# A change to a kernel

A Trainium2 kernel in raw Bass. Each change is traced through the code before it is run; then its result is given, and at the end why.

## The inputs

From the reference program:

~~~python
kernel_name = 'mk_vit_tower_cls_d2_tok_img1024_r4_108501'
~~~

The reference program's inputs, by name, type and shape:

~~~text
x: float32 [8, 1, 512, 256]
cls_tok: float32 [1, 1, 256]
L0_tok_w_qkv: float32 [768, 256]
L0_tok_b_qkv: float32 [768]
L0_tok_w_out: float32 [256, 256]
L0_tok_b_out: float32 [256]
L0_attn_W_alpha_w: float32 [256, 256]
L0_attn_W_alpha_b: float32 [256]
L0_attn_W_B_w: float32 [256, 256]
L0_attn_W_B_b: float32 [256]
L0_attn_W_C_w: float32 [256, 256]
L0_attn_W_C_b: float32 [256]
L0_attn_D_param: float32 [256]
L0_attn_ln_w: float32 [256]
L0_attn_ln_b: float32 [256]
L0_ffn_w1: float32 [1024, 256]
L0_ffn_conv_w: float32 [1024, 1, 3]
L0_ffn_conv_b: float32 [1024]
L0_ffn_w2: float32 [256, 1024]
L1_attn_W_in: float32 [1024, 256]
L1_attn_conv_w: float32 [512, 1, 4]
L1_attn_conv_b: float32 [512]
L1_attn_A_log: float32 [512, 16]
L1_attn_W_dt: float32 [512, 64]
L1_attn_b_dt: float32 [512]
L1_attn_W_B: float32 [16, 256]
L1_attn_W_C: float32 [16, 256]
L1_attn_W_out: float32 [256, 512]
L1_ffn_w_gate: float32 [1024, 256]
L1_ffn_w_up: float32 [1024, 256]
L1_ffn_w_down: float32 [256, 1024]
~~~

## The kernel

This version passes the check below. Parts that the changes do not touch are left out, as marked.

~~~python
# ... lines 1 to 3 stand in the diff
from concourse import mybir
F32 = mybir.dt.float32
BF16 = mybir.dt.bfloat16
ALU = mybir.AluOpType
ACT = mybir.ActivationFunctionType
AX_X = mybir.AxisListType.X
B, S, D = 8, 512, 256
T = S + 1
P = 128
KT = D // P
H, HD = 16, 16
HG = 4
NG = H // HG
QT = S // P
HID = 1024
HT = HID // P
DI, NS, DTR = 512, 16, 64
DT = DI // P
PAIR = 2
TURNS = B // PAIR
# ... lines 24 to 28 left out
BANK = 512
ROWS_MAX = 6 * HD
KROWS = ROWS_MAX + 2
Q_PARTS = (0, 0, 1, 0, 1, 2)
K_PARTS = (0, 1, 0, 2, 1, 0)
# ... lines 34 to 44 left out
DVE_TILES = 5
POOL_F = (1, 2, 4, 5, 7)
# ... lines 47 to 53 stand in the diff
    mine = [k for k in range(HT) if (k in shared) == (c in shared)]
    return p * len(mine) + mine.index(c) + 1
Q_STEPS = (3, 3, 4, 5)
QK_ORDER = ("q0", "k0", "q1", "k1")
QK_PLACE = (0, 2, 1, 3)
# ... lines 59 to 67 left out
def plan_fills():
    order = []
    def each(*names):
        for p in range(PAIR):
            order.extend((n, p) for n in names)
    def ln(q):
        each(f"mean{q}")
        each(f"var{q}")
    def quantiser(q):
        if q % 2:
            each(f"T{q}", f"I{q}", f"S{q}")
# ... lines 79 to 85 stand in the diff
        order.extend((None, None, ("v0", p), ("v1", p)))
    ln(0)
    each("a0", "a1", "u0", "u1")
    each("c0", "c1")
# ... lines 90 to 101 left out
    order.extend((f"d{c}", 1) for c in range(DT))
    order.extend((f"x{c}", 0) for c in range(DT))
    order.append(("first", 0))
    order.extend(IN_ORDER)
# ... lines 106 to 119 stand in the diff
LAG_ST, LAG_PV = 8, 10
M_TILE = 1
STEPS = HEADS + 5
O_STEP = LAG_PV + H + 3
# ... lines 124 to 147 left out
def plan_units():
    u = []
    for s in range(STEPS):
        for t in range(QT):
            if s < HEADS:
                u.append(("S", s, t))
            if t == M_TILE:
                u.extend(("M", m) for m, (h0, n) in enumerate(MAX_GROUPS) if s == h0 + n)
        if s in (O_STEP, O_STEP + 1):
            u.append(("O", 0, s - O_STEP))
# ... lines 158 to 163 stand in the diff
            return ctx.enter_context(nc.sbuf_tensor(name, shape, dt))
        signals = []
        def signal(name):
            signals.append(ctx.enter_context(nc.semaphore(name)))
            return signals[-1]
        wq = sb("wq", [P, KT, D]); wk = sb("wk", [P, KT, D]); wv = sb("wv", [P, KT, D])
# ... lines 170 to 172 left out
        w1 = sb("w1", [P, KT, HID], BF16); w2 = sb("w2", [P, HT, D], BF16)
# ... lines 174 to 196 left out
        onorm = sb("onorm", [P, NG, S])
        osb = sb("osb", [P, S]); lsum = sb("lsum", [P, S])
        negmax = sb("negmax", [P, 2, HG * QT])
        nm_rows = sb("nm_rows", [HG * QT, 2, P], BF16)
        bcp = sb("bcp", [96, PAIR, T + 1], BF16)
# ... lines 202 to 208 stand in the diff
            o = stacks[rows, h // HG, 0, h % HG:h % HG + n]
            return o if n > 1 else o[:, 0]
        def k_stack(rows, h, n=1):
            o = stacks[rows, h // HG, 1, h % HG:h % HG + n]
            return o if n > 1 else o[:, 0]
# ... lines 214 to 224 stand in the diff
                return big[:, o:o + HT * T].rearrange("p (c t) -> p c t", c=HT)
            return big[:, o:o + HT * (T + 1)].rearrange("p (c t) -> p c t", c=HT)[:, :, 1:T + 1]
        def padded(p, c):
            o = p * 2 * W8 + c * (T + 1)
# ... lines 229 to 278 left out
        def decay_pe(k):
            o = 6 * W4 + (1 + k % 2) * S
            return big[:, o:o + S]
        psum = ctx.enter_context(nc.psum_tensor("psum", [P, 8 * BANK], F32))
        def slot(name, p, rows=P):
# ... lines 284 to 289 stand in the diff
        def chunk(name, p, c):
            s, _ = FILLS[name, p]
            bank = psum[:, s * 2 * BANK:s * 2 * BANK + len(CHUNKS) * P].rearrange("p (c m) -> p c m", m=P)
# ... lines 293 to 313 left out
        turn_start = ctx.enter_context(nc.semaphore("turn_start"))
        pe_done, act_done, dve_done, pool_done = (
            ctx.enter_context(nc.semaphore(f"{n}_done")) for n in ("pe", "act", "dve", "pool"))
        weights_in = ctx.enter_context(nc.semaphore("weights_in"))
        raw_in = [ctx.enter_context(nc.semaphore(f"raw_in{n}")) for n in range(5)]
        qk_weights_in = ctx.enter_context(nc.semaphore("qk_weights_in"))
        wtot_full = ctx.enter_context(nc.semaphore("wtot_full"))
        setup_pool = ctx.enter_context(nc.semaphore("setup_pool"))
        setup_dve = ctx.enter_context(nc.semaphore("setup_dve"))
        setup_act = ctx.enter_context(nc.semaphore("setup_act"))
        stored = ctx.enter_context(nc.semaphore("stored"))
        x_in = [ctx.enter_context(nc.semaphore(f"x_in{p}")) for p in range(PAIR)]
        n_ln, n_q = 5 * PAIR, 4 * PAIR
# ... lines 327 to 332 stand in the diff
        pads = signal("pads")
        parts_stored = signal("parts_stored")
        stacked0 = [signal(f"stacked0{j}") for j in range(NG)]
# ... lines 336 to 354 left out
        affine = signal("affine")
# ... lines 356 to 364 left out
        q_scaled = signal("q_scaled")
        pool_scaled = signal("pool_scaled")
        q_first = signal("q_first")
        q_lifted = signal("q_lifted")
        q_ready = signal("q_ready")
# ... lines 370 to 375 left out
        f_silu = signal("f_silu")
# ... lines 377 to 422 left out
        prod_max = signal("prod_max")
# ... lines 424 to 430 stand in the diff
        n_qk = len(qk_weights) + 1
# ... lines 432 to 438 stand in the diff
        def col(name, k=0):
            return vec[:, VEC[name] + k:VEC[name] + k + 1]
        def q_of(q, p):
            return q * PAIR + p + 1
# ... lines 443 to 448 left out
        def q_inverse(q, p):
# ... lines 450 to 457 stand in the diff
            for q in range(4):
                readers[f"T{q}", p] = (token_max, 2 * q_of(q, p))
                readers[f"I{q}", p] = (rows_copied, 2 * q_of(q, p) - 1)
# ... lines 461 to 469 left out
            for c in range(HT):
# ... lines 471 to 474 left out
                readers[f"U{c}", p] = (prod, HT * p + c + 1)
            for c in range(DT):
                readers[f"x{c}", p] = (m_tap, 3 * (DT * p + c) + 3)
# ... lines 478 to 488 stand in the diff
            def load_x(turn, p):
# ... lines 490 to 530 stand in the diff
                def stack_quarter(j, dst, slots, t0):
                    for n, part in enumerate(slots):
                        sp.dma_start(dst(slice(HD * n, HD * n + HD), HG * j, HG),
                                     heads_of(part, 2 * t0 + j)).then_inc(stacked1[j], 16)
                def stack_max(m):
                    h0, n = MAX_GROUPS[m]
                    sp.wait_ge(unit_free, UNITS["M", m] + 1)
# ... lines 538 to 549 stand in the diff
                            sp.wait_ge(parts_stored, 16)
                        sp.wait_ge(st_full, 2 * HG * m)
# ... lines 552 to 561 stand in the diff
                for done in (pe_done, act_done, dve_done, pool_done):
                    sp.wait_ge(done, i + 1)
                if not last:
                    sp.nop(nofuse=True)
                    sp.sem_clear(signal_range)
                    sp.nop().then_inc(turn_start, 1)
            with sp.Fori(0, TURNS - 1) as i:
                turn(i, False)
            turn(TURNS - 1, True)
            sp.wait_ge(stored, 16 * B)
        @block.tensor
# ... lines 573 to 585 stand in the diff
                    slot_free(name, p)
                    o = slot(name, p, rows)
                    for a, b in ((0, SPLIT), (SPLIT, T)):
                        for n, (lhs, rhs) in enumerate(products):
                            mm = nc.tensor.matmul(o[:, a:b], lhs, rhs[:, a:b], start=(n == 0),
                                                  stop=(n == len(products) - 1))
                    mm.then_inc(full[FILLS[name, p][0]], 1)
# ... lines 593 to 598 left out
                def convolve(p, c):
                    slot_free(f"v{c}c", p)
                    o, f = slot(f"v{c}c", p), padded(p, c)
                    for a, b in ((0, SPLIT), (SPLIT, T)):
                        for k in range(3):
                            mm = nc.tensor.matmul(o[:, a:b], tap(c, k), f[:, a + k:b + k], start=(k == 0), stop=(k == 2))
# ... lines 605 to 619 left out
                def token_maxima(q, pairs=range(PAIR)):
# ... lines 621 to 627 stand in the diff
                        else:
                            pe.wait_ge(absmax_part, q_of(q, p))
                        slot_free(f"T{q}", p)
                        for c, (t0, n) in enumerate(CHUNKS):
                            mm = nc.tensor.transpose(chunk(f"T{q}", p, c)[0:n, :], mid1(p, 6)[:, t0:t0 + n], ident[:, :])
                        mm.then_inc(full[FILLS[f"T{q}", p][0]], 1)
                def token_rows(q, pairs=range(PAIR)):
                    for p in pairs:
                        if f"I{q}_{p}" in WARM:
                            warm(f"I{q}", p, WARM[f"I{q}_{p}"])
                        for name, which, step in (("I", 2, q_inverse(q, p)), ("S", 3, q_step(q, p, Q_STEPS[q]))):
# ... lines 639 to 641 left out
                            for c, (t0, n) in enumerate(CHUNKS):
                                mm = nc.tensor.matmul(o[:, t0:t0 + n], tok[0:n, p, which, c:c + 1].broadcast_to([n, P]),
                                                      ident[0:n, 0:n], start=True, stop=True)
                            mm.then_inc(full[FILLS[f"{name}{q}", p][0]], 1)
                def down_project(f, name, wt):
                    for p in range(PAIR):
                        for c in range(KT):
                            slot_free(f"{name}{c}", p)
                        for tiles in (range(DVE_TILES), range(DVE_TILES, HT)):
# ... lines 651 to 654 left out
                            for c in range(KT):
                                o = slot(f"{name}{c}", p)
                                for a, b in ((0, SPLIT), (SPLIT, T)):
                                    for k in tiles:
                                        mm = nc.tensor.matmul(o[:, a:b], wt[:, k, c * P:(c + 1) * P],
# ... lines 660 to 663 left out
                def heads_product(name, p):
                    slot_free(name, p)
                    wt, c = (wq if name[0] == "q" else wk), int(name[1])
                    for k in range(KT):
                        mm = nc.tensor.matmul(flat_slot(name, p), wt[:, k, c * P:(c + 1) * P], xin[:, p, k],
                                              start=(k == 0), stop=(k == KT - 1))
                    mm.then_inc(full[FILLS[name, p][0]], 1)
                def v_product(p, c):
                    slot_free(f"v{c}", p)
                    o = flat_slot(f"v{c}", p).rearrange("p (t e) -> p t e", t=2)
                    for t in range(2):
                        q0 = (2 * c + t) * P
                        for k in range(KT):
# ... lines 677 to 688 stand in the diff
                                                  k_stack(slice(0, ROWS_MAX), h % H), start=True, stop=True).then_inc(
                                                      unit_full, 1)
                def shifted(h, t):
# ... lines 692 to 699 left out
                    mm = nc.tensor.matmul(st_unit(v)[:, t % 2], k_stack(slice(0, KROWS), h % H)[:, t * P:(t + 1) * P],
# ... lines 701 to 703 left out
                def values(g, t):
# ... lines 705 to 708 left out
                    for j in range(HG):
                        mm = nc.tensor.matmul(pv_bank[32 * j:32 * j + 32, :], vaug[:, g // NG, t, HG * (g % NG) + j],
# ... lines 711 to 713 left out
                def project_group(p, c, g):
                    mm = nc.tensor.matmul(unit(("O", p, c)), wo[:, g, c * P:(c + 1) * P], normed(NG * p + g),
# ... lines 716 to 869 left out
                def project(o, p, c):
                    for k in range(DT):
                        mm = nc.tensor.matmul(o, wout[:, k, c * P:(c + 1) * P], mid4(p, 0)[:, k, 1:T],
# ... lines 873 to 930 left out
                for p in range(PAIR):
                    for n, name in enumerate(GU_ORDER):
                        for part, b in BETWEEN.get(2 * HT * p + n, ()):
                            if part[0] == "T":
                                token_maxima(int(part[1]), (b,))
                            elif part[0] == "I":
                                token_rows(int(part[1]), (b,))
                        if n == 0:
# ... lines 939 to 945 stand in the diff
                keep_busy(flat_slot("y0", 0), WARM_END)
# ... lines 947 to 969 stand in the diff
                return nc.scalar.activation(o, a, func, **kw)
            def load_ln_exp():
                nc.scalar.preload_act_table_set("natural_log_exp_and_others")
# ... lines 973 to 989 stand in the diff
                            wait_full(act, f"{name}{q}", p)
                            run(mid1(p, 8 + n), slot(f"{name}{q}", p), ACT.Copy).then_inc(rows_copied, 1)
                def round_last(q, p):
                    o, y = mid_bf(p, 5, HT)[:, DVE_TILES:], big8(p, 0)[:, DVE_TILES:]
                    act.wait_ge(pool_scaled, PAIR * (q // 2) + p + 1)
                    run(y, y, ACT.Identity, bias=round_bias[:, 0:1]).then_inc(q_lifted, 1)
                    act.wait_ge(q_lifted, PAIR * (q // 2) + p + 1)
                    run(o, y, ACT.Identity, bias=round_bias[:, 1:2]).then_inc(q_ready, 1)
# ... lines 998 to 1008 left out
                def rstd(n, name, row, **kw):
                    for p in range(PAIR):
                        wait_full(act, name, p)
                        run(mid1(p, row), slot(name, p), ACT.Ln, **kw).then_inc(ln_rstd, 1)
# ... lines 1013 to 1026 stand in the diff
                        act.wait_ge(pv_done, h // HG - 1)
                    run(probs[:, h // HG % 2, h % HG, 2 * u:2 * u + 2], st_unit(v), ACT.Exp,
                        scale=HD ** -0.5).then_inc(probs_ready, 1)
                def copy_outputs(r):
# ... lines 1031 to 1033 left out
                    run(osb[:, :], pv_bank, ACT.Copy).then_inc(o_copied, 1)
# ... lines 1035 to 1214 left out
                for s in range(PAIR * HT + 5):
# ... lines 1216 to 1220 left out
                    if s < PAIR * HT and c in POOL_G:
                        wait_full(act, f"G{c}", p)
                        run(big8(p, 0)[:, c], slot(f"G{c}", p), ACT.Copy).then_inc(g_copied, 1)
# ... lines 1224 to 1228 left out
                    if 0 <= p < PAIR:
                        act.wait_ge(prod, HT * p + c + 1)
                        if c >= 3:
# ... lines 1232 to 1252 stand in the diff
            def affine2(o, a, s1, s2, op0, op1=ALU.bypass):
                return V.tensor_scalar(o, a, s1, s2, op0, op1)
# ... lines 1255 to 1268 left out
            for n, raw in enumerate(raws):
                dve.wait_ge(raw_in[n], 16)
                V.tensor_reduce(wsum[:, n:n + 1], raw, AX_X, ALU.add, apply_absolute_value=True).then_inc(setup_dve, 1)
                done += 1
            dve.wait_ge(wtot_full, 1)
            affine2(wscale[:, :], wtot, 1.0 / HID, 1e-5, ALU.mult, ALU.max).then_inc(setup_dve, 1)
            done += 1
            dve.wait_ge(setup_dve, done)
# ... lines 1277 to 1288 stand in the diff
            assert done + 1 == SETUP_DVE
            dve.wait_ge(qk_weights_in, 16 * n_qk)
# ... lines 1291 to 1297 stand in the diff
                    xc = [big_un(p) if q == 3 else mid2(p, 0) for p in range(PAIR)]
                    for p in range(PAIR):
                        wait_full(dve, f"mean{q}", p)
                        V.tensor_tensor(xc[p], stream(p), over_channels(slot(f"mean{q}", p)),
                                        ALU.subtract).then_inc(ln_centered, 1)
# ... lines 1303 to 1351 left out
                def quantise(q, p, a, y, o):
                    dve.wait_ge(rows_copied, 2 * q_of(q, p) - 1)
                    V.tensor_tensor(y, a, over_channels(mid1(p, 8), KT), ALU.mult).then_inc(q_scaled, 1)
                    dve.wait_ge(q_scaled, q_of(q, p))
                    affine2(o, y, ROUND, ROUND, ALU.add, ALU.subtract).then_inc(q_ready, 1)
                def scale_tiles(q, p):
                    n = DVE_TILES
                    dve.wait_ge(rows_copied, 2 * q_of(q, p) - 1)
                    V.tensor_tensor(big8(p, 0)[:, 0:n], big8(p, 1)[:, 0:n], over_channels(mid1(p, 8), n),
                                    ALU.mult).then_inc(q_scaled, 1)
                def round_tiles(q, p):
                    n = DVE_TILES
# ... lines 1364 to 1371 stand in the diff
                            V.tensor_tensor(mid2(p, 2)[:, c], slot(f"{name}{c}", p), mid1(p, 9), ALU.mult).then_inc(
                                res_scaled, 1)
                        for c in range(KT):
# ... lines 1375 to 1394 stand in the diff
                                    flat_slot(f"v{c}", p).rearrange("p (t h e) -> p t h e", t=2, h=H),
                                    bv[:, :].rearrange("p (h e) -> p h e", h=H).unsqueeze(1).broadcast_to(
                                        [P, 2, H, HD]), ALU.add).then_inc(v_ready, 1)
# ... lines 1398 to 1403 left out
                    V.tensor_reduce(negmax[:, m % 2, k:k + 1], unit(("S", h, t)), AX_X, ALU.max,
                                    negate=True).then_inc(unit_free, 1)
# ... lines 1406 to 1434 left out
                for s in range(STEPS):
                    for t in range(QT):
                        if s < HEADS:
                            take_max(s, t)
                        if t == M_TILE:
                            for m, (h0, n) in enumerate(MAX_GROUPS):
# ... lines 1441 to 1447 stand in the diff
                        add_v(1, 1)
                    for r in range(NGRP):
                        if s == V_LAST[r] and r < DVE_NORM:
                            dve.wait_ge(o_copied, r + 1)
                            V.stream_shuffle(lsum[:, :], osb[:, :], mask=SUMS).then_inc(l_shuffled, 1)
# ... lines 1453 to 1679 left out
                for s in range(PAIR * HT + 6):
# ... lines 1681 to 1687 left out
                    if s < PAIR * HT and c not in POOL_G:
                        dve.wait_ge(rows_copied, 2 * q_of(2, p))
                        wait_full(dve, f"G{c}", p)
                        V.tensor_tensor(big8(p, 0)[:, c], slot(f"G{c}", p), mid1(p, 9), ALU.mult).then_inc(g_dve, 1)
# ... lines 1692 to 1699 left out
                        running_max(p, c)
# ... lines 1701 to 1711 stand in the diff
            G.memset(ident[:, :], 0.0).then_inc(setup_pool, 1)
            G.memset(sel[:, :], 0.0).then_inc(setup_pool, 1)
# ... lines 1714 to 1716 left out
            for c in range(3):
                pool.wait_ge(setup_pool, 3 + c)
                G.affine_select(out=sel[:, :], in_=sel[:, :], compare_op=ALU.not_equal, fill=1.0, base=-32 * c,
                                pattern=[[-1, 32]], channel_multiplier=1).then_inc(setup_pool, 1)
            pool.wait_ge(setup_dve, SETUP_DVE)
# ... lines 1722 to 1734 stand in the diff
                    G.tensor_tensor(lsum[:, :], lsum[:, :], r, ALU.mult).then_inc(o_steps, 1)
                    pool.wait_ge(o_steps, 3 * g + 1)
                    G.tensor_scalar(lsum[:, :], lsum[:, :], -1.0, 2.0, ALU.mult, ALU.add).then_inc(o_steps, 1)
                    G.tensor_tensor(r, osb[:, :], r, ALU.mult).then_inc(o_steps, 1)
                    pool.wait_ge(o_steps, 3 * g + 3)
                    G.tensor_tensor(r, r, lsum[:, :], ALU.mult).then_inc(o_normed, 1)
# ... lines 1741 to 1863 left out
~~~

## The check

Each version is built for the chip and then run in the instruction-level simulator with its race detector on. The run must end, and the outputs must be finite and agree with the reference within bounds. A version can fail by a data race, a semaphore race, a deadlock, NaN or inf, wrong values, a read of memory that it has not written, or a refusal by the build. The simulator fills memory that was never written with NaN and refuses most reads of bytes that still belong to an earlier tile.

## Change 1, to the kernel above

~~~diff
--- before.py
+++ after.py
@@ -1,3 +1,4 @@
+from collections import namedtuple
 from contextlib import ExitStack
 import numpy as np
 import concourse.bass as bass
@@ -47,7 +48,7 @@
 POOL_G = (0, 2, 3, 5, 6)
 PE_CONV = (1, 2, 4, 7)
 CONV_LAG = 3
-WARM = {"affine": 20, "T0": 12, "I1_0": 10, "T1_1": 14, "I1_1": 6, "LN3": 8, "T2": 4, "T3_1": 14, "I3_1": 6}
+WARM = {"affine": 20, "T0": 12, "I1_0": 10, "T1_1": 14, "I1_1": 6, "LN3": 8, "T2": 4}
 WARM_O = 4
 WARM_END = 8
 def tile_count(shared, p, c):
@@ -79,7 +80,6 @@
         else:
             each(f"T{q}")
             each(f"I{q}", f"S{q}")
-    order.extend((n, 0) for n in QK_ORDER)
     for a, b in (QK_ORDER[:2], QK_ORDER[2:]):
         order.extend((None, None, (a, 1), (b, 1)))
     for p in range(PAIR):
@@ -106,14 +106,14 @@
     while len(order) % 4 != 2:
         order.append(None)
     order.extend(TAIL_FILLS)
-    quantiser_end = [("T3", 1), ("I3", 1), ("S3", 1)]
-    order.extend(quantiser_end)
-    each("y0", "y1")
+    order.extend([("n0", 0), ("T3", 1), ("n1", 0), ("I3", 1), None, ("S3", 1), None, ("y0", 0), None, ("y1", 0), None, None,
+                  ("y0", 1), None, ("y1", 1)])
     return order
 FILLS = {}
 for _i, _f in enumerate(plan_fills()):
     if _f:
         FILLS[_f] = (_i % 4, sum(1 for _s, _ in FILLS.values() if _s == _i % 4))
+NEXT = [FILLS[f"n{c}", 0][0] for c in range(2)]
 NFILL = [sum(1 for s, _ in FILLS.values() if s == k) for k in range(4)]
 NGRP = PAIR * NG
 HEADS = PAIR * H
@@ -158,6 +158,7 @@
     u += [("O", 1, 0), ("O", 1, 1)]
     return u
 UNITS = {k: i for i, k in enumerate(plan_units())}
+Ahead = namedtuple("Ahead", "full high rest mid low stacked")
 def build(nc, x, w, scratch, out):
     with ExitStack() as ctx:
         def sb(name, shape, dt=F32):
@@ -202,7 +203,9 @@
         big = sb("big", [P, 2 * (2 * HT * T + 16)])
         mid = sb("mid", [P, PAIR * 4 * DT * T])
         probs = big[:, 0:2 * HG * QT * S].rearrange("p (b j k q) -> p b j k q", b=2, j=HG, k=QT)
-        qkf = big[:, 0:PAIR * 4 * S].rearrange("p (b t q) -> p b t q", b=PAIR, t=4)
+        qkf = big[:, 4 * S:2 * 4 * S].rearrange("p (t q) -> p t q", t=4)
+        W8 = HT * T + 8
+        rest0 = [osb[:, :], lsum[:, :]] + [big[:, W8 + 1 + n * S:W8 + 1 + (n + 1) * S] for n in range(2)]
         mb = mid[:, 0:H * S].bitcast(BF16)
         stacks = mb[:, 0:2 * H * S].rearrange("p (j s h q) -> p j s h q", j=NG, s=2, h=HG)
         def q_stack(rows, h, n=1):
@@ -214,11 +217,9 @@
         vaug = mid[:, H * S:H * S + PAIR * QT * H * 32].rearrange("p (b k h e) -> p b k h e", b=PAIR, k=QT, h=H)
         spare_v = [mid[:, H * S + n * S:H * S + n * S + S] for n in range(4)]
         osb2, lsum2 = spare_v[:2]
-        o_ = H * S + PAIR * QT * H * 32
         parts = [t[:, o:o + 3 * 2 * S].bitcast(BF16).rearrange("p (c t q) -> p c t q", c=3, t=4)
-                 for t, o in ((mid, o_), (big, HG * QT * S))]
-        xin = big[:, 2 * HG * QT * S - PAIR * KT * S:2 * HG * QT * S].rearrange("p (b k q) -> p b k q", b=PAIR, k=KT)
-        W8 = HT * T + 8
+                 for t, o in ((big, W8 + 1 + 2 * S), (big, 2 * W8))]
+        xin = onorm[:, :, :].rearrange("p (b k) q -> p b k q", b=PAIR)
         def big8(p, n):
             o = p * 2 * W8 + n * (W8 + 1)
             if n:
@@ -284,6 +285,9 @@
             s, _ = FILLS[name, p]
             o = s * 2 * BANK + BANK - SPLIT
             return psum[0:rows, o:o + T]
+        def ahead_bank(k):
+            o = (2 * NEXT[k // 2] + k % 2) * BANK
+            return psum[:, o:o + BANK]
         def flat_slot(name, p):
             s, _ = FILLS[name, p]
             return psum[:, s * 2 * BANK:s * 2 * BANK + BANK]
@@ -327,6 +331,8 @@
         full = [signal(f"slot{k}_full") for k in range(4)]
         qk_high = signal("qk_high")
         qk_rest = signal("qk_rest")
+        ahead = Ahead(*[signal(f"ahead_{n}") for n in Ahead._fields])
+        at_first = Ahead(*[ctx.enter_context(nc.semaphore(f"at_first_{n}")) for n in Ahead._fields])
         qk_mid = signal("qk_mid")
         qk_low = signal("qk_low")
         v_ready = signal("v_ready")
@@ -424,7 +430,7 @@
         half_max = signal("half_max")
         taps_ready = signal("taps_ready")
         raw_n = KT * HID
-        raws = [big[:, n * raw_n:(n + 1) * raw_n] for n in range(5)]
+        raws = [big[:, o:o + raw_n] for o in (0, raw_n, 2 * W8, 2 * W8 + raw_n, 2 * W8 + 2 * raw_n)]
         CLAMPED = [8 + 5 + 2 + n for n in (3, 5, 7, 9, 10)]
         raw_w = [(w1, "w1"), (w2, "w2"), (wg, "wg"), (wu, "wu"), (wd, "wd")]
         qk_weights = [(wq, "wq"), (wk, "wk")]
@@ -432,7 +438,7 @@
         plain = [(wv, "wv"), (wo, "wo"), (wa, "wa"), (wB, "wB"), (wC, "wC"), (wx, "wx"),
                  (wz, "wz"), (wbc, "wbc"), (wout, "wout")]
         n_plain = len(plain) + 2
-        wtot = psum[:, 7 * BANK:7 * BANK + 8]
+        wtot = psum[:, 2 * (1 - NEXT[0] % 2) * BANK:2 * (1 - NEXT[0] % 2) * BANK + 8]
         def heads_of(part, j):
             o = j % 2 * (P // 2)
             return scratch[part, j // 2, o:o + P // 2].rearrange("(d h) q -> d h q", d=HD)
@@ -450,8 +456,6 @@
             return q_step(q, p, 4 if q == 3 else 2)
         readers = {}
         for p in range(PAIR):
-            for k, name in enumerate(QK_ORDER):
-                readers[name, p] = (qk_rest, 12 + k + 1 if p else 3 * k + 1)
             for q in (0, 2, 3, 4):
                 readers[f"mean{q}", p] = (ln_centered, ln_of(q, p))
                 readers[f"var{q}", p] = (ln_rstd, 2 * PAIR * max(q, 1) + (2 * p if q == 4 else p) + 1)
@@ -478,11 +482,20 @@
                 readers[f"z{c}", p] = (z_silu, DT * p + c + 1)
                 readers[f"d{c}", p] = (sp_pre, DT * p + c + 1)
             readers["bc", p] = (bc_split, 6 * p + 2)
+        for k, name in enumerate(QK_ORDER):
+            readers[name, 1] = (qk_rest, k + 1)
+        for c in range(2):
+            readers[f"n{c}", 0] = (ahead.rest, 2 * c + 2)
         readers["first", 0] = (b_turned, 1)
         in_slot = {place: key for key, place in FILLS.items()}
         def wait_full(eng, name, p):
             s, n = FILLS[name, p]
             eng.wait_ge(full[s], n + 1)
+        def wait_ahead(eng, sems, k):
+            if sems is ahead and k % 2:
+                wait_full(eng, f"n{k // 2}", 0)
+            else:
+                eng.wait_ge(sems.full, k // 2 + 1 if sems is ahead else k + 1)
         block = ctx.enter_context(nc.Block())
         @block.sync
         def _(sp):
@@ -490,41 +503,34 @@
                 sp.dma_start(xin[:, p], x[turn * PAIR + p].rearrange("k p q -> p k q")).then_inc(x_in[p], 16)
             for n, (_, name) in enumerate(raw_w):
                 v = w[name].rearrange("(k p) c -> p k c", p=P)
-                sp.dma_start(big[:, n * raw_n:(n + 1) * raw_n].rearrange("p (k c) -> p k c", k=v.shape[1]),
-                             v).then_inc(raw_in[n], 16)
+                sp.dma_start(raws[n].rearrange("p (k c) -> p k c", k=v.shape[1]), v).then_inc(raw_in[n], 16)
             for t, name in qk_weights:
                 sp.dma_start(t[:, :, :], w[name].rearrange("(k p) c -> p k c", p=P)).then_inc(qk_weights_in, 16)
             sp.dma_start(vec[:, :], w["vec"]).then_inc(qk_weights_in, 16)
             load_x(0, 0)
-            sp.nop().then_inc(turn_start, 1)
             for t, name in plain:
                 sp.dma_start(t[:, :, :], w[name].rearrange("(k p) c -> p k c", p=P)).then_inc(weights_in, 16)
             sp.dma_start(wdt[:, :], w["wdt"]).then_inc(weights_in, 16)
             sp.dma_start(bv[:, :], w["bv"]).then_inc(weights_in, 16)
             load_x(0, 1)
+            def stack_part(j, part, stacked, of):
+                dst, slots = ((q_stack, Q_PARTS), (k_stack, K_PARTS))[of]
+                o = j % 2 * (P // 2)
+                for n, which in enumerate(slots):
+                    if which == part:
+                        sp.dma_start(dst(slice(HD * n, HD * n + HD), HG * j, HG),
+                                     parts[0][o:o + P // 2, part, QK_PLACE[2 * (j // 2) + of]]).then_inc(stacked, 16)
+            def stack_first(sems):
+                for part, made in enumerate((sems.high, sems.mid, sems.low)):
+                    for of in range(2):
+                        sp.wait_ge(made, of + 1)
+                        stack_part(0, part, sems.stacked, of)
+                sp.wait_ge(sems.stacked, 12 * 16)
+            stack_first(at_first)
+            sp.nop().then_inc(turn_start, 1)
             def turn(i, last):
-                def stack_heads(j):
-                    def rows(dst, slots, k, part):
-                        o = j % 2 * (P // 2)
-                        for n, which in enumerate(slots):
-                            if which == part:
-                                sp.dma_start(dst(slice(HD * n, HD * n + HD), HG * j, HG),
-                                             parts[0][o:o + P // 2, part, QK_PLACE[k]]).then_inc(stacked0[j], 16)
-                    q, k = 2 * (j // 2), 2 * (j // 2) + 1
-                    sp.wait_ge(qk_high, q + 1)
-                    rows(q_stack, Q_PARTS, q, 0)
-                    sp.wait_ge(qk_rest, 3 * q + 2)
-                    rows(q_stack, Q_PARTS, q, 1)
-                    sp.wait_ge(qk_high, k + 1)
-                    rows(k_stack, K_PARTS, k, 0)
-                    sp.wait_ge(qk_rest, 3 * q + 3)
-                    rows(q_stack, Q_PARTS, q, 2)
-                    sp.wait_ge(qk_rest, 3 * k + 2)
-                    rows(k_stack, K_PARTS, k, 1)
-                    sp.wait_ge(qk_rest, 3 * k + 3)
-                    rows(k_stack, K_PARTS, k, 2)
                 def store_parts():
-                    sp.wait_ge(qk_high, 8)
+                    sp.wait_ge(qk_high, 4)
                     sp.wait_ge(qk_mid, 4)
                     sp.wait_ge(qk_low, 4)
                     sp.dma_start(scratch.rearrange("c t p q -> p c t q"), parts[1]).then_inc(parts_stored, 16)
@@ -538,12 +544,19 @@
                     for c in range(2):
                         sp.dma_start(q_stack(slice(ROWS_MAX + c, ROWS_MAX + c + 1), h0 % H, n),
                                      nm_rows[0:QT * n, c, :]).then_inc(nm_stacked, 16)
-                for j in range(NG - 1):
-                    stack_heads(j)
+                def stack_rest(j):
+                    if j == NG // 2:
+                        sp.wait_ge(at_first.mid, 4)
+                        sp.wait_ge(at_first.low, 4)
+                    for part in range(3):
+                        for of in range(2):
+                            stack_part(j, part, stacked0[j], of)
+                for j in range(1, NG - 1):
+                    stack_rest(j)
                 for m in range(len(MAX_GROUPS)):
                     stack_max(m)
                     if m == 0:
-                        stack_heads(NG - 1)
+                        stack_rest(NG - 1)
                         store_parts()
                     if 1 <= m <= NG:
                         if m == 1:
@@ -552,10 +565,10 @@
                         stack_quarter(m - 1, q_stack, Q_PARTS, 0)
                         stack_quarter(m - 1, k_stack, K_PARTS, 2)
                 if not last:
-                    sp.wait_ge(q_ready, 4 * PAIR)
-                    sp.wait_ge(q_first, 2 * PAIR)
+                    sp.wait_ge(f_silu, HT * PAIR)
                     for p in range(PAIR):
                         load_x(i + 1, p)
+                    stack_first(ahead)
                 for p in range(PAIR):
                     sp.wait_ge(h_ready, 2 * PAIR + 2 * p + 2)
                     sp.dma_start(out[i * PAIR + p].rearrange("k p t -> p k t"), hres[:, p]).then_inc(stored, 16)
@@ -573,13 +586,25 @@
         def _(pe):
             pe.wait_ge(setup_pool, SETUP_POOL)
             pe.wait_ge(qk_weights_in, 16 * n_qk)
-            def turn_products(i):
+            def products_ahead(sems, k):
+                name = QK_ORDER[k]
+                wt, c = (wq if name[0] == "q" else wk), int(name[1])
+                for n in range(KT):
+                    mm = nc.tensor.matmul(ahead_bank(k), wt[:, n, c * P:(c + 1) * P], xin[:, 0, n], start=(n == 0),
+                                          stop=(n == KT - 1))
+                if sems is ahead and k % 2:
+                    mm.then_inc(full[FILLS[f"n{k // 2}", 0][0]], 1)
+                else:
+                    mm.then_inc(sems.full, 1)
+            def turn_products(i, last):
+                pe.wait_ge(turn_start, i + 1)
+                pe.nop(nofuse=True)
                 pe.wait_ge(setup_dve, SETUP_DVE)
                 pe.wait_ge(setup_act, SETUP_ACT)
                 pe.wait_ge(weights_in, 16 * n_plain)
                 def slot_free(name, p):
                     s, n = FILLS[name, p]
-                    if n:
+                    if n and not (last and in_slot[s, n - 1][0] in ("n0", "n1")):
                         sig, k = readers[in_slot[s, n - 1]]
                         pe.wait_ge(sig, k)
                 def fill(name, p, products, rows=P):
@@ -621,7 +646,7 @@
                     for p in pairs:
                         if q % 2 == 0 and p == 0:
                             warm(f"T{q}", p, WARM[f"T{q}"])
-                        elif q % 2 and p == 1:
+                        elif q == 1 and p == 1:
                             warm(f"T{q}", p, WARM[f"T{q}_1"])
                         if q == 3:
                             pe.wait_ge(prod_max, (HT - 1) * (p + 1))
@@ -677,12 +702,11 @@
                             mm = nc.tensor.matmul(o[:, t], xin[:, p, k, q0:q0 + P], wv[:, k],
                                                   start=(k == 0), stop=(k == KT - 1))
                     mm.then_inc(full[FILLS[f"v{c}", p][0]], 1)
-                pe.wait_ge(qk_rest, 4)
                 def unit_ready(key):
                     if UNITS[key] >= 3:
                         pe.wait_ge(unit_free, UNITS[key] - 2)
                 def scores(h, t):
-                    if t == 0 and h % HG == 0:
+                    if t == 0 and h % HG == 0 and h:
                         pe.wait_ge((stacked0 if h < H else stacked1)[h % H // HG], 12 * 16)
                     unit_ready(("S", h, t))
                     nc.tensor.matmul(unit(("S", h, t)), q_stack(slice(0, ROWS_MAX), h % H)[:, t * P:(t + 1) * P],
@@ -939,7 +963,19 @@
                             pe.wait_ge(q_ready, q_of(2, p))
                         wt, c = (wg if name[0] == "G" else wu), int(name[1])
                         fill(name, p, [(wt[:, k, c * P:(c + 1) * P], mid_bf(p, 1, 2)[:, k]) for k in range(KT)])
+                def next_heads(c):
+                    slot_free(f"n{c}", 0)
+                    if last:
+                        nc.tensor.matmul(flat_slot(f"n{c}", 0), w1[:, 0, 0:P], w1[:, 0, 0:BANK], start=True,
+                                         stop=True).then_inc(full[NEXT[c]], 1)
+                        return
+                    if c == 0:
+                        pe.wait_ge(x_in[0], i * 16 + 32)
+                    for k in (2 * c, 2 * c + 1):
+                        products_ahead(ahead, k)
+                next_heads(0)
                 token_maxima(3, (1,))
+                next_heads(1)
                 token_rows(3, (1,))
                 down_project(1, "y", wd)
                 pe.wait_ge(res_scaled, 2 * PAIR + 1)
@@ -947,23 +983,14 @@
                 for s in range(4):
                     pe.wait_ge(full[s], NFILL[s])
                 pe.drain().then_inc(pe_done, 1)
-            def first_products(turn):
-                pe.wait_ge(turn_start, turn + 1)
-                pe.nop(nofuse=True)
-                pe.wait_ge(x_in[0], turn * 16 + 16)
-                for name in QK_ORDER:
-                    wt, c = (wq if name[0] == "q" else wk), int(name[1])
-                    for k in range(KT):
-                        mm = nc.tensor.matmul(flat_slot(name, 0), wt[:, k, c * P:(c + 1) * P], xin[:, 0, k],
-                                              start=(k == 0), stop=(k == KT - 1))
-                    mm.then_inc(full[FILLS[name, 0][0]], 1)
             pe.wait_ge(setup_dve, 8 + len(raw_w))
             nc.tensor.matmul(wtot, mean_w[:, :], wsum[:, :], start=True, stop=True).then_inc(wtot_full, 1)
-            first_products(0)
+            pe.wait_ge(x_in[0], 16)
+            for k in range(4):
+                products_ahead(at_first, k)
             with pe.Fori(0, TURNS - 1) as i:
-                turn_products(i)
-                first_products(i + 1)
-            turn_products(TURNS - 1)
+                turn_products(i, False)
+            turn_products(TURNS - 1, True)
         @block.scalar
         def _(act):
             def run(o, a, func, **kw):
@@ -973,17 +1000,17 @@
             act.wait_ge(qk_weights_in, 16 * n_qk)
             act.wait_ge(setup_dve, 8)
             run(aneg[:, :], vec[:, VEC["alog"]:VEC["alog"] + DT * NS], ACT.Exp).then_inc(setup_act, 1)
-            def copy_high(p):
-                for name, c in zip(QK_ORDER, QK_PLACE):
-                    wait_full(act, name, p)
-                    run(parts[p][:, 0, c], flat_slot(name, p), ACT.Identity,
-                        bias=col("b" + name[0], int(name[1]))).then_inc(qk_high, 1)
-            def first_copies(turn):
-                act.wait_ge(turn_start, turn + 1)
+            def high_ahead(sems, k):
+                name = QK_ORDER[k]
+                wait_ahead(act, sems, k)
+                run(parts[0][:, 0, QK_PLACE[k]], ahead_bank(k), ACT.Identity,
+                    bias=col("b" + name[0], int(name[1]))).then_inc(sems.high, 1)
+            def mid_ahead(sems, k):
+                act.wait_ge(sems.rest, k + 1)
+                run(parts[0][:, 1, QK_PLACE[k]], rest0[k], ACT.Copy).then_inc(sems.mid, 1)
+            def turn_functions(i, last):
+                act.wait_ge(turn_start, i + 1)
                 act.nop(nofuse=True)
-                load_ln_exp()
-                copy_high(0)
-            def turn_functions():
                 def copy_rows(q, pairs=range(PAIR)):
                     for p in pairs:
                         for n, name in enumerate(("I", "S")):
@@ -1013,14 +1040,20 @@
                     for p in range(PAIR):
                         act.wait_ge(ln_rstd, 2 * PAIR * n + p + 1)
                         run(mid1(p, row), mid1(p, row), ACT.Exp, scale=-0.5).then_inc(ln_rstd, 1)
-                copy_high(1)
+                for name, c in zip(QK_ORDER, QK_PLACE):
+                    wait_full(act, name, 1)
+                    run(parts[1][:, 0, c], flat_slot(name, 1), ACT.Identity,
+                        bias=col("b" + name[0], int(name[1]))).then_inc(qk_high, 1)
                 for k, c in enumerate(QK_PLACE):
-                    act.wait_ge(qk_rest, 12 + k + 1)
-                    run(parts[1][:, 1, c], qkf[:, 1, c], ACT.Copy).then_inc(qk_mid, 1)
+                    act.wait_ge(qk_rest, k + 1)
+                    run(parts[1][:, 1, c], qkf[:, c], ACT.Copy).then_inc(qk_mid, 1)
                 act.wait_ge(qk_low, 4)
                 def exponentials(h, u):
                     v = 2 * h + u
                     act.wait_ge(st_full, v + 1)
+                    if v == 4:
+                        for j in range(1, NG):
+                            act.wait_ge(stacked0[j], 12 * 16)
                     if v == 2 * HG:
                         act.wait_ge(parts_stored, 16)
                     if h >= 2 * HG and h % HG == 0 and u == 0:
@@ -1232,21 +1265,38 @@
                             act.wait_ge(prod_max, (HT - 1) * p + c - 2)
                         run(mid1(p, 4 + c % 2) if c else mid1(p, 6), big8(p, 1)[:, c], ACT.Abs).then_inc(prod_abs, 1)
                 round_last(3, 0)
+                if not last:
+                    load_ln_exp()
+                    act.wait_ge(q_scaled, q_of(3, 0))
+                    act.wait_ge(pool_scaled, PAIR + 1)
+                    for k in range(4):
+                        high_ahead(ahead, k)
                 copy_rows(3, (1,))
+                if not last:
+                    for k in range(2):
+                        mid_ahead(ahead, k)
                 round_last(3, 1)
+                if not last:
+                    for k in range(2, 4):
+                        mid_ahead(ahead, k)
                 act.wait_ge(g_silu, HT * PAIR)
                 act.wait_ge(rows_copied, 2 * n_q)
                 act.drain().then_inc(act_done, 1)
-            first_copies(0)
+            load_ln_exp()
             for n, ((t, _), raw) in enumerate(zip(raw_w, raws)):
                 act.wait_ge(setup_dve, CLAMPED[n])
                 run(t[:, :, :].rearrange("p k c -> p (k c)"), raw, ACT.Identity, bias=round_bias[:, 1:2]).then_inc(
                     setup_act, 1)
+                if n in (1, 2):
+                    for k in (2 * n - 2, 2 * n - 1):
+                        high_ahead(at_first, k)
+                if n in (2, 4):
+                    for k in (n - 2, n - 1):
+                        mid_ahead(at_first, k)
             act.wait_ge(setup_act, SETUP_ACT)
             with act.Fori(0, TURNS - 1) as i:
-                turn_functions()
-                first_copies(i + 1)
-            turn_functions()
+                turn_functions(i, False)
+            turn_functions(TURNS - 1, True)
         @block.vector
         def _(dve):
             V = nc.vector
@@ -1277,12 +1327,28 @@
             V.reciprocal(winv[:, :], wscale[:, :]).then_inc(setup_dve, 1)
             done += 1
             dve.wait_ge(setup_dve, done)
+            def rest_ahead(sems, k):
+                name = QK_ORDER[k]
+                dve.wait_ge(sems.high, k + 1)
+                V.scalar_tensor_tensor(out=rest0[k], in0=ahead_bank(k), scalar=col("b" + name[0], int(name[1])),
+                                       in1=parts[0][:, 0, QK_PLACE[k]], op0=ALU.add, op1=ALU.subtract).then_inc(
+                                           sems.rest, 1)
+            def low_ahead(sems, k):
+                dve.wait_ge(sems.mid, k + 1)
+                V.tensor_tensor(parts[0][:, 2, QK_PLACE[k]], rest0[k], parts[0][:, 1, QK_PLACE[k]],
+                                ALU.subtract).then_inc(sems.low, 1)
             for n in range(len(raws) + 1):
                 if n < len(raws):
                     affine2(raws[n], raws[n], winv[:, n:n + 1], 1.0, ALU.mult, ALU.min).then_inc(setup_dve, 1)
                 if n:
                     dve.wait_ge(setup_dve, done + max(2 * n - 2, 1))
                     affine2(raws[n - 1], raws[n - 1], -1.0, ROUND, ALU.max, ALU.add).then_inc(setup_dve, 1)
+                if n in (3, 4):
+                    for k in (2 * n - 6, 2 * n - 5):
+                        rest_ahead(at_first, k)
+                if n == 4:
+                    for k in range(2):
+                        low_ahead(at_first, k)
             done += 2 * len(raws)
             dve.wait_ge(setup_act, 1)
             affine2(aneg[:, :], aneg[:, :], -1.0, None, ALU.mult).then_inc(setup_dve, 1)
@@ -1291,7 +1357,9 @@
             dve.wait_ge(weights_in, 16 * n_plain)
             dve.wait_ge(setup_dve, SETUP_DVE)
             dve.wait_ge(setup_act, SETUP_ACT)
-            with dve.Fori(0, TURNS) as i:
+            for k in range(2, 4):
+                low_ahead(at_first, k)
+            def turn_vectors(i, last):
                 dve.wait_ge(turn_start, i + 1)
                 dve.nop(nofuse=True)
                 def layer_norm(q, stream):
@@ -1364,8 +1432,8 @@
                     y, o = big8(p, 0), mid_bf(p, 5, HT)
                     dve.wait_ge(q_scaled, q_of(q, p))
                     affine2(o[:, 0:n], y[:, 0:n], ROUND, ROUND, ALU.add, ALU.subtract).then_inc(q_first, 1)
-                def add_ffn(f, name):
-                    for p in range(PAIR):
+                def add_ffn(f, name, pairs=range(PAIR)):
+                    for p in pairs:
                         dve.wait_ge(rows_copied, 2 * q_of(2 * f + 1, p))
                         for c in range(KT):
                             wait_full(dve, f"{name}{c}", p)
@@ -1375,20 +1443,12 @@
                             dve.wait_ge(res_scaled, 2 * PAIR * f + 2 * p + c + 1)
                             V.tensor_tensor(hres[:, p, c], hres[:, p, c], mid2(p, 2)[:, c], ALU.add).then_inc(
                                 h_ready, 1)
-                def split_qk(p, k):
+                def split_qk(k):
                     name, c = QK_ORDER[k], QK_PLACE[k]
-                    hi, mi, lo = (parts[p][:, n, c] for n in range(3))
-                    dve.wait_ge(qk_high, 4 * p + k + 1)
-                    V.scalar_tensor_tensor(out=qkf[:, p, c], in0=flat_slot(name, p),
-                                           scalar=col("b" + name[0], int(name[1])), in1=hi, op0=ALU.add,
+                    dve.wait_ge(qk_high, k + 1)
+                    V.scalar_tensor_tensor(out=qkf[:, c], in0=flat_slot(name, 1),
+                                           scalar=col("b" + name[0], int(name[1])), in1=parts[1][:, 0, c], op0=ALU.add,
                                            op1=ALU.subtract).then_inc(qk_rest, 1)
-                    if p == 0:
-                        dve.wait_ge(qk_rest, 3 * k + 1)
-                        V.tensor_copy(mi, qkf[:, p, c]).then_inc(qk_rest, 1)
-                        dve.wait_ge(qk_rest, 3 * k + 2)
-                        V.tensor_tensor(lo, qkf[:, p, c], mi, ALU.subtract).then_inc(qk_rest, 1)
-                for k in range(4):
-                    split_qk(0, k)
                 def add_v(p, c):
                     wait_full(dve, f"v{c}", p)
                     V.tensor_tensor(vaug[:, p, 2 * c:2 * c + 2, :, 0:HD],
@@ -1441,7 +1501,7 @@
                                 if s == h0 + n:
                                     split_max(m)
                     if 1 <= s < 5:
-                        split_qk(1, s - 1)
+                        split_qk(s - 1)
                     if 5 <= s < 8:
                         add_v((s - 5) // 2, (s - 5) % 2)
                     if s == 7:
@@ -1701,11 +1761,24 @@
                 scale_tiles(3, 0)
                 scales(3, 1)
                 round_tiles(3, 0)
+                if not last:
+                    for k in range(4):
+                        rest_ahead(ahead, k)
                 scale_tiles(3, 1)
+                if not last:
+                    for k in range(2):
+                        low_ahead(ahead, k)
                 round_tiles(3, 1)
-                add_ffn(1, "y")
+                add_ffn(1, "y", (0,))
+                if not last:
+                    for k in range(2, 4):
+                        low_ahead(ahead, k)
+                add_ffn(1, "y", (1,))
                 dve.wait_ge(h_ready, 4 * PAIR)
                 dve.drain().then_inc(dve_done, 1)
+            with dve.Fori(0, TURNS - 1) as i:
+                turn_vectors(i, False)
+            turn_vectors(TURNS - 1, True)
         @block.gpsimd
         def _(pool):
             G = nc.gpsimd
@@ -1722,13 +1795,12 @@
             with pool.Fori(0, TURNS) as i:
                 pool.wait_ge(turn_start, i + 1)
                 pool.nop(nofuse=True)
-                pool.wait_ge(qk_rest, 12)
                 G.memset(stacks[ROWS_MAX:KROWS, :, 1].rearrange("p j h q -> p j (h q)"), 1.0).then_inc(pads, 1)
                 pool.wait_ge(pads, 1)
                 G.memset(vaug[:, :, :, :, HD:32].rearrange("p b k h e -> p (b k h) e"), 1.0).then_inc(pads, 1)
                 for k, c in enumerate(QK_PLACE):
                     pool.wait_ge(qk_mid, k + 1)
-                    G.tensor_tensor(parts[1][:, 2, c], qkf[:, 1, c], parts[1][:, 1, c], ALU.subtract).then_inc(qk_low, 1)
+                    G.tensor_tensor(parts[1][:, 2, c], qkf[:, c], parts[1][:, 1, c], ALU.subtract).then_inc(qk_low, 1)
                 for g in range(DVE_NORM):
                     pool.wait_ge(l_inverse, 2 * g + 2)
                     r = normed(g)
~~~

### Trace

1. The diff, hunk by hunk.
 - `WARM` loses `T3_1` and `I3_1`. The pair-0 q/k fills leave `plan_fills`. The tail becomes n0, T3, n1, I3, gap, S3, gap, y0, gap, y1, two gaps, y0(1), gap, y1(1). `NEXT` is new.
 - `qkf` moves to floats 2048..4095 of `big`. `rest0` is `osb`, `lsum` and `big` 4113..5136. `parts[0]` is `big` 5137..8208 and `parts[1]` is 8224..11295. `xin` becomes `onorm`.
 - `ahead_bank`, `ahead` (cleared signals) and `at_first` (plain semaphores) are new. `raws`, `wtot` and `readers` change.
 - SP: `stack_first(at_first)` comes before the first `turn_start`. `stack_rest` runs in the turn. `stack_first(ahead)` runs at the turn's end.
 - PE, ACT and DVE make pair 0's heads at setup and again at each turn's end. The DVE loop is split, and Pool loses `wait_ge(qk_rest, 12)`.

2. Do the setup buffers collide? `W8` = 8*513+8 = 4112. `raws` sit at 0, 2048, 8224, 10272 and 12320, 2048 floats each. `rest0[2:4]` and `parts[0]` use 4113..8208, which lies between 4096 and 8224. They are disjoint.

3. Does setup deadlock?
 - DVE enters the clamp loop with `setup_dve` 15. After n=1 it is 18, after n=2 20, after n=3 22, after n=4 24, after n=5 25.
 - ACT copies high 0 and 1 after raw 1, threshold 20. DVE asks for them at n=3.
 - High 2 and 3 follow raw 2, threshold 22, and DVE asks at n=4. Mid 0 and 1 wait for rest 2, given at n=3. Low 0 and 1 wait for mid 2.
 - Mid 2 and 3 follow raw 4, threshold 25. Low 2 and 3 come after the loop. Every count is reachable.
 - `vec` in `rest_ahead` is covered through `at_first.high`, because ACT waited on `qk_weights_in`.

4. Fill slots. Call n0's slot b.
 - T3 is b+1, n1 b+2, I3 b+3, S3 b+1, y0(0) b+3, y1(0) b+1, y0(1) b and y1(1) b+2.
 - y0(1) waits `ahead.rest` 2 and y1(1) waits 4, and both are produced. In the last turn those waits are skipped, where the only earlier writer is a matmul on the same in-order PE.
 - Even k uses `ahead.full` 1 and 2, odd k uses the slot's full count. Two banks per slot keep a PE write away from the ACT read. `wtot` has the other slot parity, so it misses all four banks.

5. Does `xin` in `onorm` lose data? Both are 2048 floats. The pv matmuls of group 0 follow pair 1's v products on PE, and `normed` is made from their output. The reload waits `f_silu` 16. Other uses of `onorm` in left-out lines are not visible. Nothing printed fails.

6. Attention reuse of `big`.
 - Probs buffer 0 holds head h at 2048*h. Head 1 covers `qkf`, but ACT waits `qk_low` 4 first.
 - Head 2 begins at 4096 and would hit `rest0` and `parts[0]`. At `v == 4` ACT waits for `stacked0[1..3]` at 192, which is 12 DMAs of 16. The group 2 copy itself waited `at_first.low` 4.
 - Buffer 1 waits for `parts_stored`. This closes.

7. Turn-end deadlock?
 - ACT highs need PE's n0 and n1, the x load and `q_scaled`. DVE rests follow `round_tiles(3, 0)`.
 - ACT then copies rows, which releases `scale_tiles(3, 1)`. Mid 0 and 1 follow, then low 0 and 1. Low 2 and 3 follow `round_last(3, 1)`, which needs Pool and DVE work already issued. There is no cycle.
 - `parts[0]` lies in `big8(0, 1)`. Its last scaling reads are covered by the waits for `q_scaled` and `pool_scaled`.

8. Are the semaphores fresh? `x_in[0]` is 16 at first and 32 after turn 0's reload, matching `i * 16 + 32`. The increments of `ahead.full`, `high`, `rest`, `mid` and `low` are drained before the done marks, and SP itself waits for `ahead.stacked`. `at_first` is plain but allocated between signals, and `stack_rest(2)` waits `at_first.mid` 4 in every turn. If `signal_range` runs from first to last number, turn 1 would hang. That line is left out, so it stays open.

9. Where does `stack_first(ahead)` write? `mb = mid[:, 0:H * S].bitcast(BF16)`. Group 0 is 2*4*512 bf16 elements, floats 0..2047 of `mid`. q has 0..1023 and k has 1024..2047, on rows 0..95. SP waits only for `f_silu` and for `ahead.high`, `mid` and `low`.

10. What else uses those bytes at that time?
 - `add_ffn(1, "y", (0,))` runs `V.tensor_tensor(mid2(p, 2)[:, c], slot(...), mid1(p, 9), ALU.mult)`, then adds it to `hres`.
 - The definition of `mid2` is left out. `mid` is PAIR*16 tiles of 513. Other printed uses fit tile units: abs maxima in 4, 5 and 6, scale rows in 8 and 9.
 - On that reading `mid2(0, 2)` is floats 1026..2051, which overlaps `k_stack` of group 0.

11. Is there an order between the two?
 - The last k part waits `ahead.low` 2. DVE gives it in `low_ahead` 0 and 1, before `add_ffn` for pair 0.
 - DVE then waits only for `y0`/`y1` full, `ahead.mid` and its own counts. Nothing waits for `ahead.stacked` except SP.
 - `slot_free` on PE looks at `ahead.rest`, not at the stacking. The DMA and the DVE write and read of `mid2(0, 2)` are therefore unordered under that layout. Before the change, stacking began after `turn_start`, behind `dve_done`, which closed this pair.

12. Pool's removed wait: the pads memset on `stacks` writes rows 96 and 97, while group 0 is on rows 0..95 and was stacked before `turn_start`; the one on `vaug` lies behind the stacks in `mid`. The remaining groups also use rows 0..95. It closes.

13. Weighing. Setup, slots, probs reuse and counts hold. Two risks rest partly on left-out lines. One is early stacking into `mid` beside the FFN residual scratch of pair 0, already in turn 0. The other is the clear range around `at_first`, in turn 1. The first comes earlier and is better supported by the printed offsets. The forecast is a data race on `mid`, with real room for a pass if `mid2` lies elsewhere.

Verdict before the run: it fails with a data race (chance of passing: 45 in 100).

### Result

The version deadlocked.

~~~text
DeadlockException: Deadlock detected!
simulate(): machine quiescent with 21 timeline(s) still parked — deadlock:
  core 0 I-10230: parked on SemWait { wait: SyncWait { sync_type: semaphore, id: 159, ant_name: Some("l_inverse"), wait_mode: sem_ge_imm, wait_value: Some(2), wait_reg: None }, receive_overhead_ns: 35 }
  core 0 I-111: parked on SemWait { wait: SyncWait { sync_type: semaphore, id: 134, ant_name: Some("at_first_mid"), wait_mode: sem_ge_imm, wait_value: Some(4), wait_reg: None }, receive_overhead_ns: 0 }
  core 0 I-5007: parked on SemWait { wait: SyncWait { sync_type: semaphore, id: 154, ant_name: Some("st_full"), wait_mode: sem_ge_imm, wait_value: Some(1), wait_reg: None }, receive_overhead_ns: 8 }
[cut]
~~~

## Trying a fix

Step 8 found it. I-111 waits for `at_first_mid` 4, which `stack_rest(2)` asks for in every turn but only setup supplies. Its id, 134, lies among the signals, likely inside the left-out `signal_range` that SP clears. A repair can keep `at_first` outside that range.

~~~diff
--- before.py
+++ after.py
@@ -329,9 +329,9 @@
         x_in = [ctx.enter_context(nc.semaphore(f"x_in{p}")) for p in range(PAIR)]
         n_ln, n_q = 5 * PAIR, 4 * PAIR
+        at_first = Ahead(*[ctx.enter_context(nc.semaphore(f"at_first_{n}")) for n in Ahead._fields])
         full = [signal(f"slot{k}_full") for k in range(4)]
         qk_high = signal("qk_high")
         qk_rest = signal("qk_rest")
         ahead = Ahead(*[signal(f"ahead_{n}") for n in Ahead._fields])
-        at_first = Ahead(*[ctx.enter_context(nc.semaphore(f"at_first_{n}")) for n in Ahead._fields])
         qk_mid = signal("qk_mid")
         qk_low = signal("qk_low")
~~~

With `at_first` allocated before `full`, the first signal printed, a clear from the first signal to the last leaves its counts at 4, so `stack_rest(2)` passes in every turn. The number of semaphores is unchanged, and the cleared signals stay contiguous. Later turns may hide a second fault. The overlap of early stacking with `mid2(0, 2)` stays open, though the deadlock likely came after turn 0 ended without a race report. A pass is more likely than not. Chance of passing: 82 in 100.

The patched version passed the check.

The run confirms that moving `at_first` before `full` ends the deadlock, and it shows no race in the early stacking; the patched version was not run on a chip. The patch cures the fault and gives up no overlap or part of the change. The clear range rests on a left-out line. The forecast's "leaves its counts at 4" is false for `at_first.stacked`, which reaches 192. No other place needs mending.

## Why change 1 failed

The rule, from the code: a semaphore raised only at setup and waited for in every turn must lie outside the range that `sp.sem_clear(signal_range)` clears. Before the change the pair-0 stacking waited only for `qk_high` and `qk_rest`, which every turn raised anew, so the clear did it no harm. A chip would hang too: the Trainium skill's page on debugging hangs names unsatisfiable semaphore waits as a usual cause.

The trace in hindsight. Step 8 had the mechanism and the turn: "If `signal_range` runs from first to last number, turn 1 would hang." It left the matter open. The printed code favoured that reading: the name says range, one `sem_clear` takes it, and the other plain semaphores printed were allocated before `full`. Step 13 then ranked it below a weaker suspicion.

Steps 9 to 11 supplied a layout for `mid2(0, 2)`, floats 1026 to 2051, although its definition is left out. The patched version keeps the same early stacking and `add_ffn` order and passed the race detector, so no such race was found there. The assumed layout was never established. Step 11's "DVE then waits only for `y0`/`y1` full, `ahead.mid` and its own counts" is also false: `add_ffn` first waits for `rows_copied`, though that wait does not order it after the stacking.

Step 3's "Every count is reachable" is about the setup and is true; it does not cover the waits in the turn loop. Step 6 closed `parts[0]` with "The group 2 copy itself waited `at_first.low` 4". That wait orders something in turn 0 only. In later turns of the patched version it finds the count already at 4, and the order comes from `low_ahead` being issued before DVE's drain and `dve_done`, behind which `turn_start` stands.

To carry over. When a change adds a once-only semaphore to a kernel that clears a range of semaphores each turn, check its allocation place against the range, and run every loop wait on it for the second turn, after the clear.
